# A change to a kernel

A Trainium2 kernel in raw Bass for eight cores. Each change is traced through the code before it is run; then its result is given, and at the end why.

## The inputs

From the reference program:

~~~python
kernel_name = 'mk_sandwich_d1_jaxref_r8_49f40a'
~~~

The reference program's inputs, by name, type and shape, before any split over the cores:

~~~text
L0_attn_x: float32 [8, 512, 128]
L0_attn_w_qkv: float32 [128, 6144]
L0_attn_w_out: float32 [1024, 128]
L0_ffn_router_W: float32 [128, 15]
L0_ffn_router_b: float32 [15]
L0_ffn_sW1: float32 [128, 128]
L0_ffn_sb1: float32 [128]
L0_ffn_sW2: float32 [128, 128]
L0_ffn_sb2: float32 [128]
L0_ffn_eW1: float32 [15, 128, 128]
L0_ffn_eb1: float32 [15, 128]
L0_ffn_eW2: float32 [15, 128, 128]
L0_ffn_eb2: float32 [15, 128]
~~~

## The kernel

This version passes the check below. Parts that the changes do not touch are left out, as marked.

~~~python
from contextlib import ExitStack
import concourse.bass as bass
from concourse import mybir
CORES = 8
P = 128
S, D = 512, 128
H = 8
NT = S // P
E = 15
EA = E + 1
EP = 16
TOPK = 3
SCALE = float(D) ** -0.5
EPS = 1e-5
MASKED = -1e30
BIG = 3e38
# ... lines 17 to 19 left out
HALVES = [(0, NT // 2), (NT // 2, NT)]
# ... lines 21 to 24 left out
UNITS = [full(0), full(1)] + [half_of_two(n, h, h + 1) for n in range(2) for h in range(2, H, 2)]
NU = len(UNITS)
HALF_DONE = [max(u for u in range(NU) if any(lo <= t < hi for _, t in UNITS[u])) for lo, hi in HALVES]
LAST = NU - 1
assert HALF_DONE == [NU - 4, LAST]
def runs_of(u):
    heads = [h for h, _ in UNITS[u]]
    return [(h, heads.index(h), heads.index(h) + heads.count(h)) for h in sorted(set(heads))]
def first_slots(u):
    return [c for c, (_, t) in enumerate(UNITS[u]) if t == 0]
# ... lines 35 to 38 left out
def groups_of(u):
    groups = []
    for c in rows_of(u):
        if groups and UNITS[u][c][1] == 0:
            groups[-1].append(c)
        else:
            groups.append([c])
    return groups
def p_place(u, c, j):
    t, first = UNITS[u][c][1], UNITS[u][0][1]
    if len(runs_of(u)) == 1:
        return (NT - 1) * j + t
    return (NT - 1) * (c // 2) + j + t if first == 0 else 2 * NT * (c // 2) + 2 * j + t - first
P_TILES = 4 * NT
GROUP0 = [sum(len(groups_of(w)) for w in range(u)) for u in range(NU + 1)]
def attends_of(u):
    last = groups_of(u)[-1]
    every = [(run, j) for run in runs_of(u) for j in range(UNITS[u][run[2] - 1][1] + 1)]
# ... lines 57 to 65 stand in the diff
    after_expert = {0: [("x1_normalise", 1)], 3: [("x1_turned", 1)], 7: [("logits", 1)],
                    9: [("exp_gates", 1), ("gates", 1)], 10: [("top_gates", 1)], 12: [("add_shared", 0)],
                    13: [("gates_turned", 1)], 14: [("gate_bias", 1)]}
    steps = [("att_moved", 1, 0)]
    for e in range(EARLY_HIDDEN, E):
        steps.append(("hidden", 0, e))
# ... lines 72 to 91 stand in the diff
                   [("hidden", 0, 2), ("hidden", 0, 3), ("exp_gates", 0, 0), ("gates", 0, 0)],
# ... lines 93 to 101 stand in the diff
    return slice(t * P, (t + 1 if to is None else to) * P)
def castle_moe(nc, x, w_qkv, w_out, router_w, router_b, s_w1, s_b1, s_w2, s_b2, e_w1, e_b1, e_w2, e_b2, out):
    ALU, ACT, AX = mybir.AluOpType, mybir.ActivationFunctionType, mybir.AxisListType
    ctx = ExitStack()
    with ctx:
        def sb(name, shape, dt=F32):
            return ctx.enter_context(nc.sbuf_tensor(name, shape, dt))
        vu = sb("vu", [P, NT, H * D])
        hidden = vu[:, :, :].rearrange("p t n -> p (t n)").rearrange("p (e n) -> p e n", e=EA)
        vp_hi, vp_lo = sb("vp_hi", [P, NT - 1, H * D], F32R), sb("vp_lo", [P, NT - 1, H * D], F32R)
        MID_TILE, LAST_TILE = (hi - 1 for _, hi in HALVES)
        vp_whole = {MID_TILE: sb("vp_mid", [P, H * D]), LAST_TILE: sb("vp_last", [P, H * D])}
# ... lines 114 to 122 left out
        w_raw = dict(vu=work[:, 5 * 1024:6 * 1024], qu=work[:, 6 * 1024:7 * 1024],
                     **{n: vu[:, t, :] for t, n in enumerate(["ku", "q", "k", "v"])})
# ... lines 125 to 142 left out
        ffn, result, normed, x1, shared, weighed = (late[:, n * S:(n + 1) * S].rearrange("p (t n) -> p t n", t=NT) for n in range(6))
# ... lines 144 to 148 left out
        w2 = sb("w2", [P, EA, D])
# ... lines 150 to 152 left out
        rb = sb("rb", [P, E])
# ... lines 154 to 162 left out
        stats, mv = sb("stats", [P, NT, 6]), sb("mv", [P, NT, 2])
        var_eps, rstd, half_power = sb("var_eps", [P, NT]), sb("rstd", [P, NT]), sb("half_power", [P, NT])
        y_t, y_hi, y_lo = xn_t, qu_hi, qu_lo
        top, route_sum, route_inv = sb("top", [P, NT]), sb("route_sum", [P, NT]), sb("route_inv", [P, NT])
        N_MAX = 8
        logits, gates = sb("logits", [P, NT, E]), sb("gates", [P, NT, E + N_MAX - TOPK])
        top8, chosen, others = sb("top8", [P, NT, N_MAX]), sb("chosen", [P, NT, N_MAX]), sb("others", [P, NT, E + N_MAX - TOPK])
        cw, cw_t = sb("cw", [P, NT, EA]), sb("cw_t", [EA, S])
        bank = [ctx.enter_context(nc.psum_tensor(f"bank{n}", [P, 512], F32)) for n in range(8)]
        b_att, b_q, b_u, b_la = bank[0], bank[1], bank[2], bank[3]
        b_rows, b_pt = bank[4:6], bank[6:8]
        N_VALUES = 16
        VALUE_BANK = [0, 1, 0, 1, 5, 4, 7, 5, 7, 0, 4, 5, 1, 7, 6, 0]
        VALUES_V = [1, 3] + list(range(8, 15))
        VALUES_A = [0, 2, 4, 5, 6, 7, 15]
        HID_BANK = [b_la, *b_rows]
        YE_BANK = [*b_pt, b_att]
        b_tokens = [b_pt[1], b_q]
        b_tail = [b_u, b_q]
        def value_bank(k):
            return bank[VALUE_BANK[k]]
        names = """zeros_made x_loaded wo_loaded ffn_loaded rb_loaded consts_made stored
            wt_made wt_moved_a wt_moved_v prod_made prod_hi prod_lo wu_hi_made wu_lo_made w1_hi_made w1_lo_made
            mid_made silu_zeroed b1_made b1_moved
            xn_ready xt_made xhi_made xlo_made xt_whole val_made val_hi val_moved_a val_moved_v
            q_made u_made qhi_made qlo_made u_moved uhi_made quku_made tanh_la la_made su_made tanh_made silu_made silu_masked
# ... lines 189 to 195 stand in the diff
                at = p_place(u, slots[-1], 0) * P
                yield dst[:, at:at + 2 * P], src[:, 0:2 * P]
                return
            at = 0
            for c in sorted(slots):
                tiles, place = UNITS[u][c][1] + 1, p_place(u, c, 0)
                n = min(tiles, NT - 1)
                step = p_place(u, c, 1) - place
                first = min(place, P_TILES - step * n)
                blocks = dst[:, first * P:(first + step * n) * P].rearrange("p (j q) -> p j q", j=n)
                yield (blocks[:, :, (place - first) * P:(place - first + 1) * P],
                       src[:, at:at + n * P].rearrange("p (j q) -> p j q", j=n))
# ... lines 208 to 220 left out
        def p_bank(u, g):
            return (b_pt[0], b_pt[1], b_q, b_pt[0] if u == LAST else b_u)[g]
        block = ctx.enter_context(nc.Block())
        xv = x.rearrange("(t p) d -> p t d", p=P)
        ov = out.rearrange("(t p) d -> p t d", p=P)
# ... lines 226 to 232 left out
        def _(sp):
            sp.dma_start(x_in[:, :, :], xv).then_inc(s["x_loaded"], 16)
            for n in order[0:2] + ["vu"] + order[2:]:
                sp.dma_start(w_raw[n], w_qkv[:, QKVS[n] * 1024:(QKVS[n] + 1) * 1024]).then_inc(s["w_" + n], 16)
            sp.dma_start(wo_raw[:, :, :], w_out.rearrange("(h p) n -> p h n", p=P)).then_inc(s["wo_loaded"], 16)
            sp.dma_start(w1_raw[:, 0:E, :], e_w1.rearrange("e d n -> d e n")).then_inc(s["ffn_loaded"], 16)
            sp.dma_start(w1_raw[:, E, :], s_w1).then_inc(s["ffn_loaded"], 16)
            sp.dma_start(w2[:, 0:E, :], e_w2.rearrange("e d n -> d e n")).then_inc(s["ffn_loaded"], 16)
            sp.dma_start(w2[:, E, :], s_w2).then_inc(s["ffn_loaded"], 16)
            sp.dma_start(b1_raw[0:E, :], e_b1).then_inc(s["ffn_loaded"], 16)
            sp.dma_start(b1_raw[E:EA, :], s_b1.rearrange("(a n) -> a n", a=1)).then_inc(s["ffn_loaded"], 16)
            sp.dma_start(b2[0:E, :], e_b2).then_inc(s["ffn_loaded"], 16)
# ... lines 245 to 254 stand in the diff
            g.memset(ident[:, :], 0.0).then_inc(s["consts_made"], 1)
            g.memset(quarter[:, :, :], 0.25).then_inc(s["consts_made"], 1)
            g.memset(chosen[:, :, TOPK:N_MAX], -1.0).then_inc(s["consts_made"], 1)
            g.memset(gates[:, :, E:], -1.0).then_inc(s["consts_made"], 1)
            g.memset(rw[:, E:EP], 0.0).then_inc(s["consts_made"], 1)
            g.memset(cw[:, :, E:EA], 1.0).then_inc(s["consts_made"], 1)
            g.memset(half_power[:, :], -0.5).then_inc(s["consts_made"], 1)
            pool.wait_ge(s["consts_made"], 7)
            g.affine_select(out=ident[:, :], in_=ident[:, :], compare_op=ALU.not_equal, fill=1.0, base=0,
                            pattern=[[-1, P]], channel_multiplier=1).then_inc(s["consts_made"], 1)
            g.affine_select(out=quarter[:, :, :], in_=quarter[:, :, :], compare_op=ALU.is_gt, fill=0.0, base=0,
                            pattern=[[0, NT], [-1, P]], channel_multiplier=1).then_inc(s["consts_made"], 1)
            norms = [0]
            def inverse_root(lo, hi):
                norms[0] += 1
                pool.wait_ge(s["var_made"], norms[0])
                g.tensor_tensor(rstd[:, lo:hi], var_eps[:, lo:hi], half_power[:, lo:hi], ALU.pow).then_inc(s["rstd_made"], 1)
# ... lines 272 to 275 left out
            def unit(u):
                for n, c in enumerate(rows_of(u)):
                    if u == LAST - 1 and n == 1:
                        inverse_root(*HALVES[0])
                    pool.wait_ge(s["inv_made"], NT * u + n + 1)
                    g.tensor_scalar(probs(u, c), probs(u, c), row_inv[:, c:c + 1], 1.0,
                                    ALU.mult, ALU.mult).then_inc(s["row_normed"], 1)
                if u + 1 < NU:
                    mask_silu(u + 1)
                if u == LAST - 1:
                    inverse_root(*HALVES[0])
            def join_values(half):
                c = slice(half * 512, half * 512 + 512)
                pool.wait_ge(s["val_moved_v"], VALUES_V.index(8 + 2 * MID_TILE + half) + 1)
                g.tensor_tensor(vp_whole[MID_TILE][:, c], vp_hi[:, MID_TILE, c].bitcast(F32), vp_lo[:, MID_TILE, c].bitcast(F32), ALU.add)\
                    .then_inc(s["mid_made"], 1)
            def join_turned(n):
                t = tile(*HALVES[n])
                pool.wait_ge(s["ylo_made"], n + 1)
                g.tensor_tensor(y_t[:, t], y_hi[:, t].bitcast(F32), y_lo[:, t].bitcast(F32), ALU.add).then_inc(s["y_joined"], 1)
            def split_w1(part):
                pool.wait_ge(s["w1_hi_made"], part + 1)
                e = slice(part * EA // W1_PARTS, (part + 1) * EA // W1_PARTS)
                g.tensor_tensor(w1_lo[:, e, :], w1_raw[:, e, :], w1_hi[:, e, :].bitcast(F32), ALU.subtract)\
                    .then_inc(s["w1_lo_made"], 1)
            def add_shared(n, e):
                lo, hi = HALVES[n]
                k = SHARED_ORDER.index((n, e))
                pool.wait_ge(s["bias_moved"], n + 1)
                pool.wait_ge(s["ye_weighed"], HALF_TILES * (k + 1))
                if k:
# ... lines 307 to 320 stand in the diff
            pool.wait_ge(s["prod_made"], 2 * len(products))
            g.memset(silu_zeros, 0.0).then_inc(s["silu_zeroed"], 1)
            mask_silu(0)
            for u in range(NU):
                unit(u)
                if u < 2:
                    join_values(u)
                elif u < 2 + W1_PARTS:
                    split_w1(u - 2)
                if u == LAST:
                    join_turned(0)
            for stage, n, e in FFN_STEPS:
                if stage in ("att_stats", "x1_stats", "finish"):
                    inverse_root(*HALVES[n])
# ... lines 335 to 343 stand in the diff
            def mm3(dst, a_hi, a_lo, c_hi, c_lo, start=True, stop=True, skip=False):
                mm(dst, a_lo, c_hi, start=start, stop=False, skip_group_check=skip)
                mm(dst, a_hi, c_lo, start=False, stop=False, skip_group_check=skip)
                return mm(dst, a_hi, c_hi, start=False, stop=stop, skip_group_check=skip)
            def value_group(k):
                before = [n for n in range(k) if VALUE_BANK[n] == VALUE_BANK[k]]
                if before:
                    wait_values(before[-1])
                elif VALUE_BANK[k] == VALUE_BANK[1]:
                    pe.wait_ge(s["xlo_made"], 1)
                if k == 12:
# ... lines 355 to 362 left out
            def wait_values(k):
                if k in VALUES_V:
                    pe.wait_ge(s["val_moved_v"], VALUES_V.index(k) + 1)
                else:
                    pe.wait_ge(s["val_moved_a"], VALUES_A.index(k) + 1)
            def project(dst, hi_part, lo_part, u, made):
# ... lines 369 to 371 left out
                last.then_inc(s[made], 1)
            def project_u(u):
                project(b_u, mu_hi, mu_lo, u, "u_made")
            def project_q(u):
                project(b_q, mq_hi, mq_lo, u, "q_made")
            def lookahead_logits(u):
# ... lines 378 to 380 left out
                if len(runs_of(u)) == 1:
                    for c, (_, t) in enumerate(UNITS[u]):
                        last = mm(b_la[:, tile(c)], xn_t[:, tile(t)], qu_t[:, tile(c)], start=True, stop=True)
                else:
                    for c in range(HALF_TILES):
# ... lines 386 to 388 left out
            def lookahead_sum(u):
                pe.wait_ge(s["la_made"], u + 1)
                for c, (h, t) in enumerate(UNITS[u]):
                    last = mm(b_la[:, tile(c)], la_t[:, c, :], vu[:, t, h * D:(h + 1) * D], start=True, stop=True)
                last.then_inc(s["su_made"], 1)
            def score_row(u, n):
# ... lines 395 to 398 left out
                if c in first_slots(u):
                    last = mm(row_place(u, n), q_first[:, first_slots(u).index(c), :], xn_t[:, 0:w], start=True, stop=True)
# ... lines 401 to 403 left out
            def transpose_rows(u, g):
                slots = groups_of(u)[g]
                pe.wait_ge(s["row_normed"], NT * u + rows_of(u).index(slots[-1]) + 1)
# ... lines 407 to 410 left out
                elif g == 3:
# ... lines 412 to 418 left out
            def attend(u, products):
                early, late = attends_of(u) if products else ([], [])
                for (h, a, b), j in products:
# ... lines 422 to 424 left out
                    done = ((h, a, b), j) == late[-1] and u in HALF_DONE
                    if j == UNITS[u][b - 1][1]:
                        if j == MID_TILE:
                            pe.wait_ge(s["mid_made"], 2)
                        last = mm(b_att[:, tile(j)], vp_whole[j][:, c], p_last[u % 2][:, b // HALF_TILES - 1, :],
                                  start=False, stop=done, skip_group_check=True)
                    else:
                        last = mm3(b_att[:, tile(t, t + b - c0)], vp_hi[:, j, c], vp_lo[:, j, c],
                                   p_hi[u % 2][:, at:at + (b - c0) * P], p_lo[u % 2][:, at:at + (b - c0) * P],
                                   start=u == 0 and ((h, a, b), j) == (early + late)[0], stop=done, skip=True)
                    if done:
# ... lines 436 to 501 left out
            def router_logits(n):
                lo, hi = HALVES[n]
                pe.wait_ge(s["y_joined"], n + 1)
                for t in range(lo, hi):
                    last = mm(b_tail[n][:, t * EP:(t + 1) * EP], y_t[:, tile(t)], rw[:, :], start=True, stop=True)
                last.then_inc(s["logits_made"], 1)
            def gates_turned(n):
                lo, hi = HALVES[n]
                pe.wait_ge(s["cw_ready"], n + 1)
                for t in range(lo, hi):
                    last = nc.tensor.transpose(b_tail[n][0:EA, tile(t)], cw[:, t, :], ident[:, :])
                last.then_inc(s["cwt_made"], 1)
            def gate_bias(n):
                lo, hi = HALVES[n]
                pe.wait_ge(s["cwt_moved"], n + 1)
                pe.wait_ge(s["hid_ready"], HIDDEN_ORDER.index((n, E)) + 1)
                for t in range(lo, hi):
                    mm(b_tail[n][:, tile(t)], cw_t[:, tile(t)], b2[:, :], start=True, stop=False)
                    last = mm(b_tail[n][:, tile(t)], hidden[:, E, tile(t - lo)], w2[:, E, :], start=False, stop=True)
                last.then_inc(s["bias_made"], 1)
            def hidden_layer(n, e):
                lo, hi = HALVES[n]
                k, w = HIDDEN_ORDER.index((n, e)), (hi - lo) * P
                if e == E:
                    pe.wait_ge(s["ylo_made"], n + 1)
                    pe.wait_ge(s["w1_lo_made"], W1_PARTS)
                if 0 < k < len(HID_BANK):
                    pe.wait_ge(s["row_maxed"], NT * NU - len(HID_BANK) + k + 1)
                if k >= len(HID_BANK):
# ... lines 531 to 549 stand in the diff
                elif stage == "x1_turned":
                    x1_turned(n)
                elif stage == "logits":
                    router_logits(n)
                elif stage == "gates_turned":
                    gates_turned(n)
                elif stage == "gate_bias":
                    gate_bias(n)
# ... lines 558 to 564 stand in the diff
                if k >= 4:
                    pe.wait_ge(s["wt_moved_a" if k % 2 == 0 else "wt_moved_v"], (k - 4) // 2 + 1)
                for n in range(4):
                    c = (half * 4 + n) * D
                    last = nc.tensor.transpose(bank[4 + k % 4][:, tile(n)], w_raw[order[m]][:, c:c + D], ident[:, :])
                last.then_inc(s["wt_made"], 1)
            def multiply_weights(k):
                _, left, right = products[k // 2]
                half = k % 2
                pe.wait_ge(s["wt_moved_v" if half else "wt_moved_a"], (left if right is None else right) + 1)
                if right is None:
                    pe.wait_ge(s["wo_loaded"], 16)
                if k >= 2:
                    pe.wait_ge(s["prod_lo"], k - 1)
                for n in range(4):
                    h = half * 4 + n
                    rhs = wo_raw[:, h, :] if right is None else w_t[:, right, h * D:(h + 1) * D]
                    last = mm(bank[PRODUCT_BANK[k]][:, tile(n)], w_t[:, left, h * D:(h + 1) * D], rhs, start=True, stop=True)
                last.then_inc(s["prod_made"], 1)
            pe.wait_ge(s["zeros_made"], 1)
            for _ in range(WARM_UP):
                mm(b_att[:, 0:P], p_last[0][:, 0, :], p_last[0][:, 0, :], start=True, stop=True)
# ... lines 587 to 590 left out
            for t in range(NT):
                last = nc.tensor.transpose(b_q[:, tile(t)], xn[:, t, :], ident[:, :])
# ... lines 593 to 636 left out
            for todo in FFN_STEPS:
                ffn_step(*todo)
        @block.scalar
        def _(act):
            a = nc.scalar.activation
            def move_values(k):
# ... lines 643 to 645 left out
                if k < 8:
                    a(vu[:, t, c], value_bank(k)[:, :], ACT.Copy).then_inc(s["val_moved_a"], 1)
                elif k < 14:
                    a(vp_hi[:, t, c], value_bank(k)[:, :], ACT.Copy).then_inc(s["val_hi"], 1)
                else:
                    a(vp_whole[LAST_TILE][:, c], value_bank(k)[:, :], ACT.Copy).then_inc(s["val_moved_a"], 1)
            def move_u(u):
                act.wait_ge(s["u_made"], u + 1)
                if len(runs_of(u)) == 1:
                    a(qu_t[:, :], b_u[:, :], ACT.Copy).then_inc(s["u_moved"], 1)
                else:
                    a(qu_hi[:, :], b_u[:, :], ACT.Copy).then_inc(s["uhi_made"], 1)
            def q_high(u):
                act.wait_ge(s["q_made"], u + 1)
                heads, split = split_queries(u)
                if split < S // heads:
                    a(q_first[:, 0:heads, :], by_head(b_q, heads)[:, :, 0:P], ACT.Copy)
                a(by_head(q_hi, heads)[:, :, S // heads - split:], by_head(b_q, heads)[:, :, S // heads - split:], ACT.Copy)\
                    .then_inc(s["qhi_made"], 1)
            def tanh_logits(u):
                act.wait_ge(s["quku_made"], u + 1)
                a(b_la[:, :], b_la[:, :], ACT.Tanh, scale=0.5).then_inc(s["tanh_la"], 1)
            def tanh_sums(u):
                act.wait_ge(s["su_made"], u + 1)
                a(tanh_su[:, :, :], b_la[:, :].rearrange("p (t q) -> p t q", q=P), ACT.Tanh, scale=-1.0)\
                    .then_inc(s["tanh_made"], 1)
            def exp_row(u, n):
                c = rows_of(u)[n]
                act.wait_ge(s["row_maxed"], NT * u + n + 1)
                a(probs(u, c), probs(u, c), ACT.Exp, bias=neg_max[:, c:c + 1], scale=-1.0,
                  accum_out=row_sum[:, c:c + 1]).then_inc(s["row_exped"], 1)
            def p_high(u, g):
                act.wait_ge(s["pt_made"], GROUP0[u] + g + 1)
                tiles = sum(UNITS[u][c][1] + 1 for c in groups_of(u)[g])
                for c in groups_of(u)[g]:
                    if UNITS[u][c][1] == UNITS[u][-1][1]:
                        a(p_last[u % 2][:, (c + 1) // HALF_TILES - 1, :], p_bank(u, g)[:, tile(tiles - 1)], ACT.Copy)
                for dst, src in p_blocks(p_hi[u % 2], p_bank(u, g), u, groups_of(u)[g]):
                    last = a(dst, src, ACT.Copy)
                last.then_inc(s["pt_hi"], 1)
            def att_moved(n):
                t = tile(*HALVES[n])
                act.wait_ge(s["att_made"], n + 1)
                a(att_t[:, t], b_att[:, t], ACT.Copy).then_inc(s["att_moved"], 1)
            def y_high(n):
                t = tile(*HALVES[n])
                act.wait_ge(s["yt_made"], n + 1)
                a(y_hi[:, t], b_tail[n][:, t], ACT.Copy).then_inc(s["yhi_made"], 1)
# ... lines 694 to 716 left out
            def w1_high(part):
                e = slice(part * EA // W1_PARTS, (part + 1) * EA // W1_PARTS)
                act.wait_ge(s["ffn_loaded"], 16 * 9)
                a(w1_hi[:, e, :], w1_raw[:, e, :], ACT.Copy).then_inc(s["w1_hi_made"], 1)
            def exp_gates(n):
                lo, hi = HALVES[n]
                act.wait_ge(s["logits_shifted"], n + 1)
                a(gates[:, lo:hi, 0:E], logits[:, lo:hi, :], ACT.Exp).then_inc(s["gates_exped"], 1)
            def move_gates(n):
                t = tile(*HALVES[n])
                act.wait_ge(s["cwt_made"], n + 1)
                a(cw_t[:, t], b_tail[n][0:EA, t], ACT.Copy).then_inc(s["cwt_moved"], 1)
            def relu(n, e):
                lo, hi = HALVES[n]
# ... lines 731 to 746 stand in the diff
                a(shared[:, lo:hi, :], b_tail[n][:, tile(lo, hi)].rearrange("p (t n) -> p t n", n=D), ACT.Copy).then_inc(s["bias_moved"], 1)
            def ffn_step(stage, n, e):
                if stage == "att_moved":
                    att_moved(n)
                elif stage == "x1_turned":
                    y_high(n)
                elif stage == "exp_gates":
                    exp_gates(n)
                elif stage == "gates_turned":
                    move_gates(n)
                elif stage == "hidden":
# ... lines 758 to 765 stand in the diff
            def product_high(k):
                act.wait_ge(s["prod_made"], k + 1)
                hi = prod_dst[products[k // 2][0]][0]
                a(hi[:, (k % 2) * 512:(k % 2) * 512 + 512], bank[PRODUCT_BANK[k]][:, :], ACT.Copy,
                  scale=1.0 if k >= 4 else SCALE).then_inc(s["prod_hi"], 1)
            move_weights(0)
            move_weights(2)
            act.wait_ge(s["xt_made"], 1)
            a(xn_hi[:, :], b_q[:, :], ACT.Copy).then_inc(s["xhi_made"], 1)
            act.wait_ge(s["w_vu"], 16)
            a(wu_hi[:, :], w_raw["vu"], ACT.Copy).then_inc(s["wu_hi_made"], 1)
# ... lines 777 to 800 left out
            a(b1[:, :], b_pt[0][:, 0:EA], ACT.Copy).then_inc(s["b1_moved"], 1)
# ... lines 802 to 804 left out
            for todo in LAST_UNIT_STEPS[-1] + FFN_STEPS:
                ffn_step(*todo)
        @block.vector
        def _(dve):
            v = nc.vector
            norms, summed, steps = [0], [0], [0]
            def row_sums(tiles, lo, hi, wait_tile=None):
                norms[0] += 1
                for t in range(lo, hi):
                    if wait_tile:
                        wait_tile(t)
                    v.bn_stats(stats[:, t, :], tiles(t)).then_inc(s["stats_made"], 1)
                    summed[0] += 1
            def row_variances(lo, hi):
                for t in range(lo, hi):
                    dve.wait_ge(s["stats_made"], summed[0] - hi + t + 1)
                    last = v.bn_aggr(mv[:, t, :], stats[:, t, :])
                last.then_inc(s["mv_made"], 1)
                dve.wait_ge(s["mv_made"], norms[0])
                v.tensor_scalar(var_eps[:, lo:hi], mv[:, lo:hi, 1], EPS, None, ALU.add).then_inc(s["var_made"], 1)
            def row_stats(tiles, lo, hi):
                row_sums(tiles, lo, hi)
                row_variances(lo, hi)
            def normalise(dst, tiles, lo, hi):
                dve.wait_ge(s["rstd_made"], norms[0])
                for t in range(lo, hi):
                    last = v.tensor_scalar(dst[:, t, :], tiles(t), mv[:, t, 0:1], rstd[:, t:t + 1], ALU.subtract, ALU.mult)
# ... lines 832 to 834 left out
            def att_tile(t):
                return b_tokens[t // HALF_TILES][:, tile(t)]
            def x1_tile(t):
                return x1[:, t, :]
            def ffn_tile(t):
                return ffn[:, t, :]
            def low_part(dst, src, hi):
                return v.tensor_tensor(dst, src, hi.bitcast(F32), ALU.subtract)
# ... lines 843 to 851 left out
            def p_low(u, g):
                dve.wait_ge(s["pt_hi"], GROUP0[u] + g + 1)
                slots = groups_of(u)[g]
                for (dst, src), (hi, _) in zip(p_blocks(p_lo[u % 2], p_bank(u, g), u, slots), p_blocks(p_hi[u % 2], p_bank(u, g), u, slots)):
                    last = low_part(dst, src, hi)
                last.then_inc(s["pt_moved"], 1)
            def q_low(u):
                dve.wait_ge(s["qhi_made"], u + 1)
                heads, split = split_queries(u)
                low_part(*(by_head(q, heads)[:, :, S // heads - split:] for q in (q_lo, b_q, q_hi))).then_inc(s["qlo_made"], 1)
            def u_low(u):
                if len(runs_of(u)) == 2:
                    dve.wait_ge(s["uhi_made"], sum(len(runs_of(w)) == 2 for w in range(u + 1)))
                    low_part(qu_lo[:, :], b_u[:, :], qu_hi[:, :]).then_inc(s["u_moved"], 1)
            def lookahead(u):
                dve.wait_ge(s["tanh_la"], u + 1)
                v.scalar_tensor_tensor(la_t[:, :, :], b_la[:, :].rearrange("p (t q) -> p t q", q=P), 1.0,
                                       quarter[:, :, :], ALU.add, ALU.mult).then_inc(s["la_made"], 1)
            def silu(u):
                dve.wait_ge(s["tanh_made"], u + 1)
                v.scalar_tensor_tensor(diag[u % 2], tanh_su[:, :, :], 1.0, b_la[:, :].rearrange("p (t q) -> p t q", q=P),
                                       ALU.subtract, ALU.mult).then_inc(s["silu_made"], 1)
            def max_row(u, n):
# ... lines 875 to 877 left out
                v.tensor_tensor_reduce(out=probs(u, c), in0=row_place(u, n), in1=neg_silu[u % 2][:, c, S - w:S],
                                       scale=-1.0, scalar=BIG, op0=ALU.add, op1=ALU.min,
# ... lines 880 to 887 left out
            def att_normalise(n):
                lo, hi = HALVES[n]
                normalise(normed, att_tile, lo, hi).then_inc(s["att_normed"], 1)
                dve.wait_ge(s["att_normed"], n + 1)
                v.tensor_tensor(x1[:, lo:hi, :], normed[:, lo:hi, :], x_in[:, lo:hi, :], ALU.add).then_inc(s["x1_ready"], 1)
            def x1_sums(n):
                dve.wait_ge(s["x1_ready"], n + 1)
                row_sums(x1_tile, *HALVES[n])
            def x1_stats(n):
                x1_sums(n)
                row_variances(*HALVES[n])
# ... lines 899 to 904 left out
            def unit(u):
# ... lines 906 to 908 left out
                if u == LAST:
                    row_variances(*HALVES[0])
# ... lines 911 to 958 left out
            def step(ins):
                ins.then_inc(s["route_step"], 1)
                steps[0] += 1
            def wait_step():
                dve.wait_ge(s["route_step"], steps[0])
            def shift_logits(n):
                lo, hi = HALVES[n]
                wide = [P, hi - lo, E]
                dve.wait_ge(s["logits_made"], n + 1)
                dve.wait_ge(s["rb_loaded"], 16)
                raw = b_tail[n][:, lo * EP:hi * EP].rearrange("p (t e) -> p t e", e=EP)[:, :, 0:E]
                step(v.tensor_tensor(logits[:, lo:hi, :], raw, rb[:, :].unsqueeze(1).to_broadcast(wide), ALU.add))
# ... lines 971 to 973 left out
                v.tensor_tensor(logits[:, lo:hi, :], logits[:, lo:hi, :], top[:, lo:hi].unsqueeze(2).to_broadcast(wide),
                                ALU.subtract).then_inc(s["logits_shifted"], 1)
            def softmax_gates(n):
                lo, hi = HALVES[n]
                dve.wait_ge(s["gates_exped"], n + 1)
                step(v.tensor_reduce(route_sum[:, lo:hi], gates[:, lo:hi, 0:E], AX.X, ALU.add))
# ... lines 980 to 982 left out
                step(v.tensor_tensor(gates[:, lo:hi, 0:E], gates[:, lo:hi, 0:E], route_inv[:, lo:hi].unsqueeze(2).to_broadcast([P, hi - lo, E]), ALU.mult))
            def top_gates(n):
                lo, hi = HALVES[n]
                wait_step()
                for t in range(lo, hi):
                    last = v.max(top8[:, t, :], gates[:, t, 0:E])
                step(last)
                wait_step()
                step(v.tensor_copy(chosen[:, lo:hi, 0:TOPK], top8[:, lo:hi, 0:TOPK]))
                wait_step()
                for t in range(lo, hi):
                    last = v.match_replace(others[:, t, :], chosen[:, t, :], gates[:, t, :], 0.0)
# ... lines 995 to 1040 stand in the diff
                elif stage == "gates":
                    softmax_gates(n)
                elif stage == "top_gates":
                    top_gates(n)
                elif stage == "att_stats":
                    att_stats(n)
                elif stage == "att_normalise":
                    att_normalise(n)
                elif stage == "x1_stats":
                    x1_stats(n)
                elif stage == "x1_normalise":
# ... lines 1052 to 1060 stand in the diff
                    finish(n)
            def move_weights(k):
                dve.wait_ge(s["wt_made"], k + 1)
                v.tensor_copy(w_t[:, k // 2, 512:1024], bank[4 + k % 4][:, :]).then_inc(s["wt_moved_v"], 1)
            def product_low(k):
                dve.wait_ge(s["prod_hi"], k + 1)
                hi, lo = prod_dst[products[k // 2][0]]
                c = slice((k % 2) * 512, (k % 2) * 512 + 512)
                v.scalar_tensor_tensor(lo[:, c], bank[PRODUCT_BANK[k]][:, :], 1.0 if k >= 4 else SCALE,
                                       hi[:, c].bitcast(F32), ALU.mult, ALU.subtract).then_inc(s["prod_lo"], 1)
            v.memset(p_last[0][:, 0, :], 0.0).then_inc(s["zeros_made"], 1)
            dve.wait_ge(s["x_loaded"], 16)
# ... lines 1073 to 1077 left out
            low_part(xn_lo[:, :], b_q[:, :], xn_hi[:, :]).then_inc(s["xlo_made"], 1)
# ... lines 1079 to 1103 left out
            for todo in sum(LAST_UNIT_STEPS[len(groups_of(LAST)) - 1:], []) + FFN_STEPS:
                ffn_step(*todo)
INS = ["x", "w_qkv", "w_out", "router_W", "router_b", "sW1", "sb1", "sW2", "sb2", "eW1", "eb1", "eW2", "eb2"]
def kernel(**inputs):
# ... lines 1108 to 1112 left out
    for n in INS:
        a = np.ascontiguousarray(inputs[("L0_attn_" if n in INS[:3] else "L0_ffn_") + n])
        arrays[f"in_{n}"] = a
        args.append(nc.dram_tensor(f"in_{n}", a.shape[1:] if n == "x" else a.shape, F32, kind="ExternalInput").ap())
    args.append(nc.dram_tensor("out", (S, D), F32, kind="ExternalOutput").ap())
# ... lines 1118 to 1121 left out
~~~

## The check

Each version is built for the chip and then run in the instruction-level simulator with its race detector on. The run must end, and the outputs must be finite and agree with the reference within bounds. A version can fail by a data race, a semaphore race, a deadlock, NaN or inf, wrong values, a read of memory that it has not written, or a refusal by the build. The simulator fills memory that was never written with NaN and refuses most reads of bytes that still belong to an earlier tile. The race detector takes semaphore waits and drains, with what follows from them, as order. Queue order serves between TensorE's matmuls and transposes, except in the row-tile case below; on another engine it does not order a compute instruction's write after an earlier compute instruction's read, whatever the distance. It also counts as data races, when nothing orders them, two engines on one PSUM bank and 32-partition quadrant, reads included; two matmuls from different row tiles of one tiling mode into one bank and quadrant; and two Pool instructions in which different Q7 cores both read or both write the same 16 partitions, the cores being counted from each operand's start partition. A wait on an engine's compute instruction covers its earlier compute instructions. Most reads of SBUF or PSUM bytes last written under another tensor's name are refused, padding included.

## Change 1, to the kernel above

~~~diff
--- before.py
+++ after.py
@@ -57,9 +57,11 @@
     late = [(run, j) for run, j in every if any(run[1] <= c < run[2] and UNITS[u][c][1] >= j for c in last)]
     return [a for a in every if a not in late], late
 HID_LAG = 8
-ADD_SHARED = 13
+ADD_SHARED = 11
 MAKE_RESULT = 0
-SHARED = [(0, 1, 4, 7, 10), (1, 4, 7, 10)]
+HID_SLOTS = [1, 2, 3, 5, 6, 8, 9, 10, 11]
+BY_TILE = 3
+SHARED = [(0, 1, 4, 7, 10), (1, 4, 6, 8)]
 def ffn_steps():
     after_hidden = {6: [("top_gates", 0)], 7: [("att_tokens", 1)], 8: [("att_stats", 1)], 9: [("att_normalise", 1)],
                     10: [("x1_stats", 1)], 11: [("gates_turned", 0)], 13: [("gate_bias", 0)]}
@@ -72,20 +74,25 @@
         steps += [(stage, n, 0) for stage, n in after_hidden.get(e, [])]
     hidden = [("hidden", 1, e) for e in [E, *range(E)]]
     for e in range(E):
-        steps.append(("expert", 0, e))
+        steps += [("expert", 0, (e, t)) for t in range(*HALVES[0])]
         steps += [(stage, n, 0) for stage, n in after_expert.get(e, [])]
         if e >= HID_LAG:
             steps.append(hidden.pop(0))
     steps.append(("finish", 0, 0))
-    for e in range(E):
-        if hidden:
+    for e in range(E - BY_TILE):
+        if e in HID_SLOTS:
             steps.append(hidden.pop(0))
-        steps.append(("expert", 1, e))
+        steps += [("expert", 1, (e, t)) for t in range(*HALVES[1])]
         if e == MAKE_RESULT:
             steps.append(("result", 0, 0))
         if e == ADD_SHARED:
             steps.append(("add_shared", 1, 0))
-    return steps + [("finish", 1, 0)]
+    assert not hidden
+    first, last = range(*HALVES[1])
+    steps += [("expert", 1, (e, first)) for e in range(E - BY_TILE, E)]
+    steps += [("expert", 1, (E - BY_TILE, last)), ("tile_stats", 1, first)]
+    steps += [("expert", 1, (e, last)) for e in range(E - BY_TILE + 1, E)]
+    return steps + [("tile_stats", 1, last), ("tile_result", 1, first), ("tile_result", 1, last)]
 EARLY_HIDDEN = 6
 LAST_UNIT_STEPS = [[], [],
                    [("hidden", 0, E), ("hidden", 0, 0), ("hidden", 0, 1), ("logits", 0, 0)],
@@ -93,9 +100,11 @@
                    [("hidden", 0, 4), ("hidden", 0, 5)]]
 FFN_STEPS = ffn_steps()
 HIDDEN_ORDER = [(n, e) for stage, n, e in sum(LAST_UNIT_STEPS, []) + FFN_STEPS if stage == "hidden"]
-EXPERT_ORDER = [(n, e) for stage, n, e in FFN_STEPS if stage == "expert"]
+YE_ORDER = [(n, *which) for stage, n, which in FFN_STEPS if stage == "expert"]
+SHARED_TILES = [(n, e, t) for n, e, t in YE_ORDER if e in SHARED[n]]
+OWN_TILES = [(n, e, t) for n, e, t in YE_ORDER if e not in SHARED[n]]
+EXPERT_ORDER = [(n, e) for n, e, t in YE_ORDER if t == HALVES[n][0]]
 SHARED_ORDER = [(n, e) for n, e in EXPERT_ORDER if e in SHARED[n]]
-OWN_ORDER = [(n, e) for n, e in EXPERT_ORDER if e not in SHARED[n]]
 HALF_TILES = NT // 2
 W1_PARTS = 4
 def tile(t, to=None):
@@ -189,7 +198,7 @@
             row_made row_maxed row_exped inv_made row_normed pt_made pt_hi pt_moved att_made att_moved atok_made
             stats_made mv_made var_made rstd_made att_normed x1_ready x1n_ready yt_made yhi_made ylo_made y_joined
             logits_made logits_shifted gates_exped route_step cw_ready
-            cwt_made cwt_moved bias_made bias_moved hid_made hid_ready ye_made ye_added ye_weighed shared_added shared_joined ffn_normed ffn_centred result_ready""".split()
+            cwt_made cwt_moved bias_made bias_moved hid_made hid_ready ye_made ye_added ye_weighed shared_added shared_joined ffn_normed ffn_centred result_ready first_ready last_ready""".split()
         s = {n: ctx.enter_context(nc.semaphore(n)) for n in names + ["w_" + n for n in QKVS]}
         def p_blocks(dst, src, u, slots):
             if len(slots) == 2 and len(runs_of(u)) == 2:
@@ -245,10 +254,13 @@
             sp.dma_start(b2[E:EA, :], s_b2.rearrange("(a n) -> a n", a=1)).then_inc(s["ffn_loaded"], 16)
             sp.dma_start(rw[:, 0:E], router_w).then_inc(s["ffn_loaded"], 16)
             sp.dma_start(rb[:, :], router_b.partition_broadcast(P)).then_inc(s["rb_loaded"], 16)
-            for n, (lo, hi) in enumerate(HALVES):
-                sp.wait_ge(s["result_ready"], n + 1)
-                sp.dma_start(ov[:, lo:hi, :], result[:, lo:hi, :]).then_inc(s["stored"], 16)
-            sp.wait_ge(s["stored"], 16 * len(HALVES))
+            lo, hi = HALVES[0]
+            sp.wait_ge(s["result_ready"], 1)
+            sp.dma_start(ov[:, lo:hi, :], result[:, lo:hi, :]).then_inc(s["stored"], 16)
+            for t, ready in zip(range(*HALVES[1]), ("first_ready", "last_ready")):
+                sp.wait_ge(s[ready], 1)
+                sp.dma_start(ov[:, t, :], result[:, t, :]).then_inc(s["stored"], 16)
+            sp.wait_ge(s["stored"], 16 * 3)
         @block.gpsimd
         def _(pool):
             g = nc.gpsimd
@@ -307,14 +319,15 @@
                     pool.wait_ge(s["shared_added"], k)
                 w = weighed[:, HALF_TILES * (k % 2):HALF_TILES * (k % 2 + 1), :]
                 g.tensor_tensor(shared[:, lo:hi, :], shared[:, lo:hi, :], w, ALU.add).then_inc(s["shared_added"], 1)
-            def make_result(n):
-                lo, hi = HALVES[n]
-                pool.wait_ge(s["rstd_made"], norms[0])
+            made = [0]
+            def make_result(lo, hi, rooted, ready):
+                pool.wait_ge(s["rstd_made"], rooted)
                 for t in range(lo, hi):
                     last = g.tensor_scalar(normed[:, t, :], ffn[:, t, :], mv[:, t, 0:1], rstd[:, t:t + 1], ALU.subtract, ALU.mult)
                 last.then_inc(s["ffn_normed"], 1)
-                pool.wait_ge(s["ffn_normed"], 1)
-                g.tensor_tensor(result[:, lo:hi, :], normed[:, lo:hi, :], x1[:, lo:hi, :], ALU.add).then_inc(s["result_ready"], 1)
+                made[0] += 1
+                pool.wait_ge(s["ffn_normed"], made[0])
+                g.tensor_tensor(result[:, lo:hi, :], normed[:, lo:hi, :], x1[:, lo:hi, :], ALU.add).then_inc(s[ready], 1)
             inverse_root(0, NT)
             pool.wait_ge(s["xlo_made"], 1)
             g.tensor_tensor(xn_t[:, :], xn_hi[:, :].bitcast(F32), xn_lo[:, :].bitcast(F32), ALU.add).then_inc(s["xt_whole"], 1)
@@ -335,9 +348,13 @@
                 elif stage == "x1_turned":
                     join_turned(n)
                 elif stage == "result":
-                    make_result(n)
-                elif stage == "expert" and e in SHARED[n]:
-                    add_shared(n, e)
+                    make_result(*HALVES[0], norms[0], "result_ready")
+                elif stage == "tile_stats":
+                    inverse_root(e, e + 1)
+                elif stage == "tile_result" and e == HALVES[1][0]:
+                    make_result(e, e + 1, norms[0] - 1, "first_ready")
+                elif stage == "expert" and e[0] in SHARED[n] and e[1] == HALVES[n][1] - 1:
+                    add_shared(n, e[0])
         @block.tensor
         def _(pe):
             mm = nc.tensor.matmul
@@ -531,19 +548,19 @@
                     pe.wait_ge(s["hid_ready"], k - len(HID_BANK) + 1)
                 mm3(HID_BANK[k % len(HID_BANK)][:, 0:w], w1_hi[:, e, :], w1_lo[:, e, :], y_hi[:, tile(lo, hi)], y_lo[:, tile(lo, hi)])\
                     .then_inc(s["hid_made"], 1)
-            def output_layer(n, e):
+            def output_tile(n, e, t):
                 lo, hi = HALVES[n]
                 k = EXPERT_ORDER.index((n, e))
-                pe.wait_ge(s["hid_ready"], HIDDEN_ORDER.index((n, e)) + 1)
-                if k >= len(YE_BANK):
-                    before = EXPERT_ORDER[k - len(YE_BANK)]
-                    if before in SHARED_ORDER:
-                        pe.wait_ge(s["ye_weighed"], HALF_TILES * (SHARED_ORDER.index(before) + 1))
-                    else:
-                        pe.wait_ge(s["ye_added"], HALF_TILES * (OWN_ORDER.index(before) + 1))
-                for t in range(hi - lo):
-                    last = mm(YE_BANK[k % len(YE_BANK)][:, tile(t)], hidden[:, e, tile(t)], w2[:, e, :], start=True, stop=True)
-                last.then_inc(s["ye_made"], 1)
+                if t == lo:
+                    pe.wait_ge(s["hid_ready"], HIDDEN_ORDER.index((n, e)) + 1)
+                    if k >= len(YE_BANK):
+                        before = (*EXPERT_ORDER[k - len(YE_BANK)], HALVES[EXPERT_ORDER[k - len(YE_BANK)][0]][1] - 1)
+                        if before in SHARED_TILES:
+                            pe.wait_ge(s["ye_weighed"], SHARED_TILES.index(before) + 1)
+                        else:
+                            pe.wait_ge(s["ye_added"], OWN_TILES.index(before) + 1)
+                mm(YE_BANK[k % len(YE_BANK)][:, tile(t - lo)], hidden[:, e, tile(t - lo)], w2[:, e, :], start=True, stop=True)\
+                    .then_inc(s["ye_made"], 1)
             def ffn_step(stage, n, e):
                 if stage == "att_tokens":
                     att_tokens(n)
@@ -558,7 +575,7 @@
                 elif stage == "hidden":
                     hidden_layer(n, e)
                 elif stage == "expert":
-                    output_layer(n, e)
+                    output_tile(n, *e)
             def turn_weights(k):
                 m, half = k // 2, k % 2
                 pe.wait_ge(s["w_" + order[m]], 16)
@@ -731,16 +748,16 @@
                 k, w = HIDDEN_ORDER.index((n, e)), (hi - lo) * P
                 act.wait_ge(s["hid_made"], k + 1)
                 a(hidden[:, e, 0:w], HID_BANK[k % len(HID_BANK)][:, 0:w], ACT.Relu, bias=b1[:, e:e + 1]).then_inc(s["hid_ready"], 1)
-            def weigh_expert(n, e):
-                lo, hi = HALVES[n]
-                k, ye = SHARED_ORDER.index((n, e)), EXPERT_ORDER.index((n, e))
-                act.wait_ge(s["ye_made"], ye + 1)
-                act.wait_ge(s["cw_ready"], n + 1)
-                if k >= 2:
-                    act.wait_ge(s["shared_added"], k - 1)
-                for t in range(lo, hi):
-                    a(weighed[:, HALF_TILES * (k % 2) + t - lo, :], YE_BANK[ye % len(YE_BANK)][:, tile(t - lo)], ACT.Copy,
-                      scale=cw[:, t, e:e + 1]).then_inc(s["ye_weighed"], 1)
+            def weigh_tile(n, e, t):
+                lo, hi = HALVES[n]
+                k, bank_of = SHARED_ORDER.index((n, e)), EXPERT_ORDER.index((n, e)) % len(YE_BANK)
+                act.wait_ge(s["ye_made"], YE_ORDER.index((n, e, t)) + 1)
+                if t == lo:
+                    act.wait_ge(s["cw_ready"], n + 1)
+                    if k >= 2:
+                        act.wait_ge(s["shared_added"], k - 1)
+                a(weighed[:, HALF_TILES * (k % 2) + t - lo, :], YE_BANK[bank_of][:, tile(t - lo)], ACT.Copy,
+                  scale=cw[:, t, e:e + 1]).then_inc(s["ye_weighed"], 1)
             def move_bias(n):
                 lo, hi = HALVES[n]
                 act.wait_ge(s["bias_made"], n + 1)
@@ -758,8 +775,8 @@
                     relu(n, e)
                 elif stage == "gate_bias":
                     move_bias(n)
-                elif stage == "expert" and e in SHARED[n]:
-                    weigh_expert(n, e)
+                elif stage == "expert" and e[0] in SHARED[n]:
+                    weigh_tile(n, *e)
             def move_weights(k):
                 act.wait_ge(s["wt_made"], k + 1)
                 a(w_t[:, k // 2, 0:512], bank[4 + k % 4][:, :], ACT.Copy).then_inc(s["wt_moved_a"], 1)
@@ -995,46 +1012,41 @@
                 step(last)
                 wait_step()
                 v.tensor_tensor(cw[:, lo:hi, 0:E], gates[:, lo:hi, 0:E], others[:, lo:hi, 0:E], ALU.subtract).then_inc(s["cw_ready"], 1)
-            def add_expert(n, e):
-                lo, hi = HALVES[n]
-                k, ye = OWN_ORDER.index((n, e)), EXPERT_ORDER.index((n, e))
-                first = k == 0 or OWN_ORDER[k - 1][0] != n
-                if first:
+            def add_tile(n, e, t):
+                k, bank_of = OWN_TILES.index((n, e, t)), EXPERT_ORDER.index((n, e)) % len(YE_BANK)
+                made, weight = YE_BANK[bank_of][:, tile(t - HALVES[n][0])], cw[:, t, e:e + 1]
+                if t not in written:
                     dve.wait_ge(s["cw_ready"], n + 1)
-                dve.wait_ge(s["ye_made"], ye + 1)
-                for t in range(lo, hi):
-                    made, weight = YE_BANK[ye % len(YE_BANK)][:, tile(t - lo)], cw[:, t, e:e + 1]
-                    if first:
-                        last = v.tensor_scalar(ffn[:, t, :], made, weight, None, ALU.mult)
-                    else:
-                        if joined and joined[-1] == (n, done[0]):
-                            dve.wait_ge(s["shared_joined"], t + 1)
-                        else:
-                            wait_added(n, t)
-                        last = v.scalar_tensor_tensor(ffn[:, t, :], made, weight, ffn[:, t, :], ALU.mult, ALU.add)
-                    last.then_inc(s["ye_added"], 1)
-            def wait_added(n, t):
-                dve.wait_ge(s["ye_added"], HALF_TILES * (done[0] - 1) + t - HALVES[n][0] + 1)
+                dve.wait_ge(s["ye_made"], YE_ORDER.index((n, e, t)) + 1)
+                if t not in written:
+                    last = v.tensor_scalar(ffn[:, t, :], made, weight, None, ALU.mult)
+                else:
+                    wait_added(t)
+                    last = v.scalar_tensor_tensor(ffn[:, t, :], made, weight, ffn[:, t, :], ALU.mult, ALU.add)
+                last.then_inc(s["ye_added"], 1)
+                written[t] = ("ye_added", k + 1)
+            def wait_added(t):
+                dve.wait_ge(s[written[t][0]], written[t][1])
             def add_shared(n):
                 dve.wait_ge(s["shared_added"], sum(len(experts) for experts in SHARED[:n + 1]))
                 for t in range(*HALVES[n]):
-                    wait_added(n, t)
+                    wait_added(t)
                     v.tensor_tensor(ffn[:, t, :], shared[:, t, :], ffn[:, t, :], ALU.add).then_inc(s["shared_joined"], 1)
-                joined.append((n, done[0]))
+                    written[t] = ("shared_joined", t + 1)
             def finish(n):
                 lo, hi = HALVES[n]
-                row_sums(ffn_tile, lo, hi, lambda t: wait_added(n, t))
+                row_sums(ffn_tile, lo, hi, wait_added)
                 row_variances(lo, hi)
-                if n:
-                    for t in range(lo, hi):
-                        last = v.tensor_scalar(normed[:, t, :], ffn[:, t, :], mv[:, t, 0:1], None, ALU.subtract)
-                    last.then_inc(s["ffn_centred"], 1)
-                    dve.wait_ge(s["ffn_centred"], 1)
-                    dve.wait_ge(s["rstd_made"], norms[0])
-                    for t in range(lo, hi):
-                        last = v.scalar_tensor_tensor(result[:, t, :], normed[:, t, :], rstd[:, t:t + 1], x1[:, t, :], ALU.mult, ALU.add)
-                    last.then_inc(s["result_ready"], 1)
-            joined, done = [], [0]
+            def tile_stats(t):
+                row_sums(ffn_tile, t, t + 1, wait_added)
+                row_variances(t, t + 1)
+            def tile_result(t):
+                v.tensor_scalar(normed[:, t, :], ffn[:, t, :], mv[:, t, 0:1], None, ALU.subtract).then_inc(s["ffn_centred"], 1)
+                dve.wait_ge(s["ffn_centred"], 1)
+                dve.wait_ge(s["rstd_made"], norms[0])
+                v.scalar_tensor_tensor(result[:, t, :], normed[:, t, :], rstd[:, t:t + 1], x1[:, t, :], ALU.mult, ALU.add)\
+                    .then_inc(s["last_ready"], 1)
+            written = {}
             def ffn_step(stage, n, e):
                 if stage == "logits":
                     shift_logits(n)
@@ -1052,9 +1064,12 @@
                     x1_normalise(n)
                 elif stage == "x1_turned":
                     y_low(n)
-                elif stage == "expert" and e not in SHARED[n]:
-                    add_expert(n, e)
-                    done[0] += 1
+                elif stage == "expert" and e[0] not in SHARED[n]:
+                    add_tile(n, *e)
+                elif stage == "tile_stats":
+                    tile_stats(e)
+                elif stage == "tile_result" and e == HALVES[1][1] - 1:
+                    tile_result(e)
                 elif stage == "add_shared":
                     add_shared(n)
                 elif stage == "finish":
~~~

### Trace

1. The diff in order.
 - Constants: `ADD_SHARED` 13→11, `HID_SLOTS` and `BY_TILE` added, `SHARED[1]` becomes (1, 4, 6, 8).
 - `ffn_steps`: expert steps become one per tile, `(e, t)`; the last three experts of half 1 run tile 2 first, then tile 3; new stages `tile_stats` and `tile_result`.
 - Orders: `YE_ORDER`, `SHARED_TILES`, `OWN_TILES` are per tile; `EXPERT_ORDER` stays per expert.
 - Semaphores `first_ready` and `last_ready` added.
 - SP: half 1 is stored by two DMAs of one tile each.
 - Pool: `make_result` takes a range, a count and a semaphore; `inverse_root` runs per tile at the end.
 - PE: `output_tile`, one matmul and one `ye_made` increment per tile, into `YE_BANK`.
 - ACT: `weigh_tile`. DVE: `add_tile`, `written`, `tile_stats`, `tile_result`.

2. Step list. Does `assert not hidden` hold? `hidden` for half 1 has 16 entries; e = 8..14 in the first loop pops 7 (E, 0..5), leaving 6..14, which is nine. `HID_SLOTS` has nine values, all below `E - BY_TILE` = 12. Slot 1 pops hidden 6, slot 5 pops 9, slot 11 pops 14. Expert (1, 6) comes at e = 6, after its hidden layer; expert 14 comes after slot 11. The assertion holds, and no expert precedes its hidden layer.

3. Does a half 1 relu overwrite `hidden[:, e, :]` too early? `("hidden", 1, 0)` is issued after expert (0, 9), and its relu waits on `hid_made` of a PE instruction behind the matmuls of expert (0, 0). The Trainium skill's TensorE page says matmuls start and finish in program order, so the earlier reads are over. Closed.

4. Counts of shared experts. Tiles of (0, 0) give `ye_weighed` 1 and 2; Pool runs at `e[1] == HALVES[n][1] - 1` and waits for `HALF_TILES * (k + 1)` = 2. The last, (1, 8), is k = 8 and waits for 18; there are 9 × 2 = 18 entries in `SHARED_TILES`. DVE `add_shared(1)` after expert 11 waits for `shared_added` ≥ 5 + 4 = 9. These agree.

5. Accumulation in `ffn`. On the first trip for half 0, (0, 2, 0) is absent from `written`, so `tensor_scalar` writes and `written[0] = ("ye_added", 1)`. Tile 1 records 2. Expert 3 tile 0 waits for 1 and tile 1 for 2. After `add_shared` the entry is `("shared_joined", t + 1)`: 1, 2, then 3, 4 for half 1. At the end the order (12,2), (13,2), (14,2), (12,3) makes each wait name the previous write of the same tile. Every read of `ffn` is thus waited for.

6. End of half 1. DVE `tile_stats(2)` advances `norms`, and Pool's `inverse_root(2, 3)` advances its own; `tile_stats(3)` does so again. Pool's `make_result` for tile 2 waits for `norms[0] - 1`; its second `ffn_normed` wait is `made` = 2, after two increments. DVE waits for the full `norms[0]` and makes tile 3. `stored` reaches 48 = 16 × 3. PE waits on nothing from these stages, so no cycle through PE appears.

7. PSUM banks, the reuse side. `YE_BANK` is banks 6, 7, 0. At `t == lo` with k ≥ 3, `output_tile` waits for the last tile of the expert three before: for k = 3 on half 0 (expert 3), before = (0, 0, 1), `SHARED_TILES.index` 1, wait `ye_weighed` ≥ 2. Both earlier reads of bank 6 are finished. That side is ordered.

8. PSUM banks, within one expert. Before, `last.then_inc(s["ye_made"], 1)` fired only after both matmuls of an expert, so a reader began when PE had left the bank. Now each `mm(YE_BANK[k % len(YE_BANK)][:, tile(t - lo)], ...)` carries its own increment. Expert (0, 0): tile 0 writes bank 6 columns 0..127 and raises `ye_made` to 1; tile 1 writes bank 6 columns 128..255. Between them stands no wait, since all waits lie under `if t == lo:`.

9. Can ACT read bank 6 while PE writes tile 1? `weigh_tile(0, 0, 0)` waits `act.wait_ge(s["ye_made"], 0 + 1)`, then `cw_ready` ≥ 1, then reads bank 6 columns 0..127 on all 128 partitions. The increment to 1 comes from tile 0's matmul, not tile 1's. Does `cw_ready` order tile 1? It comes from DVE's gate chain, which does not wait on this matmul. So ACT's read and PE's second write have no order and share bank 6 in all four quadrants. The columns differ, but the Trainium skill's PSUM page says a different address in the same bank and quadrant still collides.

10. Is it the same for DVE? `add_tile(0, 2, 0)`: `YE_ORDER.index((0, 2, 0))` = 4, wait `ye_made` ≥ 5; it reads bank 0 (`b_att`) columns 0..127 while PE issues index 5 into bank 0 columns 128..255. Nothing between. The same holds for every expert in the paired part.

11. The last three: (12,2), (13,2), (14,2) go to k = 27, 28, 29, banks 6, 7, 0. (12,3) then writes bank 6 with `t != lo`, hence no wait. The wait at (14,2) is for (1, 11, 3), an earlier addition than (12,2), so DVE's read of tile 2 of expert 12 in bank 6 is unordered with it too. The distance is larger but there is still no order.

12. Legality of the new operands: Pool works on `ffn`, `mv`, `rstd`, `x1`, `normed`, `result`, all SBUF, with no PSUM operand; per-tile store views keep 128 partitions. Nothing to refuse there.

13. Weighing: counts, accumulation and final stores hold, and no wait cycle shows. Steps 8 to 11 leave PE writing a bank that ACT or DVE is free to read, from the first expert onward and in nearly every expert after, on any schedule that takes semaphores as the order. The forecast is a data race by PSUM bank conflict, met first around expert 0 of half 0 in bank 6.

Verdict before the run: it fails with a data race (chance of passing: 4 in 100).

### Result

The version failed with a data race.

~~~text
PsumBankConflict: PSUM bank conflict (core 0): Activation READ(bank6) and the earlier PE WRITE(bank6) both use PSUM bank 6, partitions 0-31, and nothing orders them: the earlier instruction is PE instruction #614 and engine Activation is only synchronized with PE instructions through #613.
Prior Instruction I-1060 :  PE Matmult out=[dt.float32@bank6_set+128:[[512, 128], [1, 128]]] in=[dt.float32@w2_set:[[2048, 128], [1, 128]], dt.float32@vu_set+128:[[4096, 128], [1, 128]]] start_tensor_calc=True stop_tensor_calc=True tile_size=(128, 128) tile_position=(0, 0)  update:S[ye_made]++1
Current Instruction I-1564 : ACT Activation wait:S[cw_ready]>=1 out=[dt.float32@late_set+2560:[[3072, 128], [1, 128]]] in=[dt.float32@bank6_set:[[512, 128], [1, 128]], 0, dt.float32@cw_set:[[64, 128], [1, 1]], 0] func=ActivationFunctionType.Copy  update:S[ye_weighed]++1
~~~

## Trying a fix

Steps 8 to 11 found this. In the message, PE #614 (I-1060) is tile 1 of the first expert, written at bank6+128; I-1564 is `weigh_tile` for tile 0, ordered only through #613. Paired readers need the pair's last increment; split experts need PE to await the first addition.

~~~diff
--- before.py
+++ after.py
@@ -104,4 +104,8 @@
 SHARED_TILES = [(n, e, t) for n, e, t in YE_ORDER if e in SHARED[n]]
 OWN_TILES = [(n, e, t) for n, e, t in YE_ORDER if e not in SHARED[n]]
+def by_tile(n, e):
+    return n == 1 and e >= E - BY_TILE
+def bank_left(n, e, t):
+    return YE_ORDER.index((n, e, t if by_tile(n, e) else HALVES[n][1] - 1)) + 1
 EXPERT_ORDER = [(n, e) for n, e, t in YE_ORDER if t == HALVES[n][0]]
 SHARED_ORDER = [(n, e) for n, e in EXPERT_ORDER if e in SHARED[n]]
@@ -560,4 +564,6 @@
                         else:
                             pe.wait_ge(s["ye_added"], OWN_TILES.index(before) + 1)
+                elif by_tile(n, e):
+                    pe.wait_ge(s["ye_added"], OWN_TILES.index((n, e, lo)) + 1)
                 mm(YE_BANK[k % len(YE_BANK)][:, tile(t - lo)], hidden[:, e, tile(t - lo)], w2[:, e, :], start=True, stop=True)\
                     .then_inc(s["ye_made"], 1)
@@ -752,5 +758,5 @@
                 lo, hi = HALVES[n]
                 k, bank_of = SHARED_ORDER.index((n, e)), EXPERT_ORDER.index((n, e)) % len(YE_BANK)
-                act.wait_ge(s["ye_made"], YE_ORDER.index((n, e, t)) + 1)
+                act.wait_ge(s["ye_made"], bank_left(n, e, t))
                 if t == lo:
                     act.wait_ge(s["cw_ready"], n + 1)
@@ -1018,5 +1024,5 @@
                 if t not in written:
                     dve.wait_ge(s["cw_ready"], n + 1)
-                dve.wait_ge(s["ye_made"], YE_ORDER.index((n, e, t)) + 1)
+                dve.wait_ge(s["ye_made"], bank_left(n, e, t))
                 if t not in written:
                     last = v.tensor_scalar(ffn[:, t, :], made, weight, None, ALU.mult)
~~~

Paired experts are read only after both matmuls. For experts 12 to 14 of half 1, PE writes tile 3 only after DVE has added tile 2 of that expert, so each bank has one user. PE's new waits name additions whose matmuls are already issued, and no wait cycle results. The remaining risk is a race in the per-tile ending or moved hidden steps that the first fault hid; recounting found none. Chance of passing: 88 in 100.

The patched version passed the check.

The pass bears out both halves of the patch together; neither was run alone, nor the patched version on a chip. It cures the fault: PE and the reader of a bank are ordered in the paired experts and in the last three. It gives up the overlap of one tile's read with the other tile's matmul in the same bank. Separate banks for the last six tiles would be another place to mend.

## Why change 1 failed

The deciding rule is one engine at a time on a PSUM bank and 32-partition quadrant, reads included, as the check states. The Trainium skill's PSUM page measures wrong reads and `PSUM_COLLISION` even at disjoint columns, so the fault is real on a chip when the two accesses overlap in time. Before the change, `last.then_inc(s["ye_made"], 1)` released both tiles of an expert after its last matmul, and the bank's next matmul waited for their reads.

The trace in hindsight. The forecast was right. Steps 8 and 9 decided it, down to the bank and the expert.

The recount agrees with the trace's numbers: nine slots for nine layers, 18 `ye_weighed` increments, k = 27, 28, 29 on banks 6, 7, 0, and `stored` 48. Step 9's remark on `cw_ready` holds as well: PE's `gates_turned(0)` waits for it before any expert, so it orders nothing after that.

Step 10's DVE conflict and step 11's conflict in the last three experts were not reported; the message names one pair only. The patched version removes both, through `bank_left` in `add_tile` and the PE wait under `elif by_tile(n, e):`.

To carry over. When a completion increment moves from the last of several matmuls in one PSUM bank to each matmul, check whether a reader on another engine, released by the first, can run while PE still writes other columns of that bank in the same 32-partition quadrant; different columns do not separate them.
